# Moving the norm guard into spare PSUM columns and the image-prompt softmax subtraction from the Vector engine to GpSimd

A Trainium2 kernel in raw Bass, reviewed for correctness before it was run.

## The reference

~~~python
import numpy as np
import jax
import jax.numpy as jnp
def _softmax(x, axis=-1):
    return jax.nn.softmax(x, axis=axis)
def _gelu(x):
    return jax.nn.gelu(x, approximate=True)
def _silu(x):
    return jax.nn.silu(x)
def _sigmoid(x):
    return jax.nn.sigmoid(x)
def _layernorm(x, axis=-1, eps=1e-05):
    m = jnp.mean(x, axis=axis, keepdims=True)
    v = jnp.var(x, axis=axis, keepdims=True)
    return (x - m) / jnp.sqrt(v + eps)
def _scatter_add(tgt, idx, src, axis=0):
    return tgt.at[idx].add(src)
def _segment_sum(src, seg, n):
    return jax.ops.segment_sum(src, seg, n)
kernel_name = 'mk_xattn_seq_d1_seqx_r4_8824ba'
def setup_inputs(seed: int=0):
    np.random.seed(seed)
    _w = jnp.asarray
    def _rec_inputs():
        import jax
        import jax.numpy as jnp
        _rk = jax.random.key(seed)
        x = -0.000719 + 1.001 * jax.random.normal(jax.random.fold_in(_rk, 1), (8, 512, 320), jnp.float32)
        _lenS = 512 - jax.random.randint(jax.random.fold_in(_rk, 7), (8,), 0, max(1, 512 // 4) + 1, jnp.int32)
        _lenS2 = 64 - jax.random.randint(jax.random.fold_in(_rk, 8), (8,), 0, max(1, 64 // 4) + 1, jnp.int32)
        _ctx_2048P = jax.random.normal(jax.random.fold_in(_rk, 11), (8, 16, 512), jnp.float32)
        _ctx_2048c = jax.random.dirichlet(jax.random.fold_in(_rk, 511), 0.3 * jnp.ones((16,), jnp.float32), (8, 64))
        _ctx_2048t = jnp.einsum('bsk,bkd->bsd', _ctx_2048c, _ctx_2048P)
        _ctx_2048t = _ctx_2048t * jax.lax.rsqrt(jnp.mean(jnp.square(_ctx_2048t)) + 1e-12) * 0.953939
        ctx_2048 = 0.00257118 + 0.99863 * (_ctx_2048t + 0.3 * jax.random.normal(jax.random.fold_in(_rk, 611), (8, 64, 512), jnp.float32))
        fside_S_0 = jax.random.uniform(jax.random.fold_in(_rk, 12), (512,), jnp.float32, 0.0, 0.999706)
        return (x, ctx_2048, fside_S_0)
    x, ctx_2048, fside_S_0 = _rec_inputs()
    def _L0_xattn_setup():
        import jax, jax.numpy as jnp
        import numpy as np
        HEADS = 20
        NUM_TOKENS = 4
        IP_SCALE = 1.0
        SEM_SCALE = 0.5
        RESCALE = 1.0
        EPS = 1e-12
        def _l2norm(x, axis=-1):
            n = jnp.sqrt(jnp.sum(x * x, axis=axis, keepdims=True))
            return x / jnp.maximum(n, EPS)
        key = jax.random.key(seed)
        ks = jax.random.split(key, 10)
        B, S, C = (2, 256, 320)
        T, E = (81, 512)
        inp = {'hidden_states': jax.random.normal(ks[0], (B, S, C), jnp.float32), 'encoder_hidden_states': jax.random.normal(ks[1], (B, T, E), jnp.float32), 'spatial_mask': jax.random.uniform(ks[2], (S,), jnp.float32), 'W_q': jax.random.normal(ks[3], (C, C), jnp.float32) * C ** (-0.5), 'W_k': jax.random.normal(ks[4], (E, C), jnp.float32) * E ** (-0.5), 'W_v': jax.random.normal(ks[5], (E, C), jnp.float32) * E ** (-0.5), 'W_k_ip': jax.random.normal(ks[6], (E, C), jnp.float32) * E ** (-0.5), 'W_v_ip': jax.random.normal(ks[7], (E, C), jnp.float32) * E ** (-0.5), 'W_out': jax.random.normal(ks[8], (C, C), jnp.float32) * C ** (-0.5), 'b_out': jnp.zeros((C,), jnp.float32)}
        return inp
    _L0_xattn_all = _L0_xattn_setup()
    _L0_xattn_in = {k: v for k, v in _L0_xattn_all.items() if k in ('W_q', 'W_k', 'W_v', 'W_k_ip', 'W_v_ip', 'W_out', 'b_out')}
    del _L0_xattn_all
    return {'x': x, 'ctx_2048': ctx_2048, 'fside_S_0': fside_S_0, 'L0_xattn_W_q': _L0_xattn_in['W_q'], 'L0_xattn_W_k': _L0_xattn_in['W_k'], 'L0_xattn_W_v': _L0_xattn_in['W_v'], 'L0_xattn_W_k_ip': _L0_xattn_in['W_k_ip'], 'L0_xattn_W_v_ip': _L0_xattn_in['W_v_ip'], 'L0_xattn_W_out': _L0_xattn_in['W_out'], 'L0_xattn_b_out': _L0_xattn_in['b_out']}
def reference(x, ctx_2048, fside_S_0, L0_xattn_W_q, L0_xattn_W_k, L0_xattn_W_v, L0_xattn_W_k_ip, L0_xattn_W_v_ip, L0_xattn_W_out, L0_xattn_b_out):
    import jax
    import jax.numpy as jnp
    def _L0_xattn_ref(hidden_states, encoder_hidden_states, spatial_mask, W_q, W_k, W_v, W_k_ip, W_v_ip, W_out, b_out):
        import jax, jax.numpy as jnp
        import numpy as np
        HEADS = 20
        NUM_TOKENS = 4
        IP_SCALE = 1.0
        SEM_SCALE = 0.5
        RESCALE = 1.0
        EPS = 1e-12
        def _l2norm(x, axis=-1):
            n = jnp.sqrt(jnp.sum(x * x, axis=axis, keepdims=True))
            return x / jnp.maximum(n, EPS)
        B, S, C = hidden_states.shape
        H = HEADS
        Dh = C // H
        attn_scale = Dh ** (-0.5)
        residual = hidden_states
        text_ehs = encoder_hidden_states[:, :-NUM_TOKENS]
        ip_ehs = encoder_hidden_states[:, -NUM_TOKENS:]
        def heads(x):
            return x.reshape(B, -1, H, Dh).transpose(0, 2, 1, 3)
        q = heads(hidden_states @ W_q)
        k_t = heads(text_ehs @ W_k)
        v_t = heads(text_ehs @ W_v)
        scores_t = jnp.einsum('bhsd,bhtd->bhst', q, k_t) * attn_scale
        probs_t = jax.nn.softmax(scores_t, axis=-1)
        text_out = jnp.einsum('bhst,bhtd->bhsd', probs_t, v_t)
        text_out = text_out.transpose(0, 2, 1, 3).reshape(B, S, C)
        k_ip = heads(ip_ehs @ W_k_ip)
        v_ip = heads(ip_ehs @ W_v_ip)
        attn_scores = jnp.einsum('bhsd,bhnd->bhsn', q, k_ip) * attn_scale
        qsem = jnp.einsum('bhst,bte->bhse', probs_t, text_ehs)
        qsem = _l2norm(qsem)
        ip_n = _l2norm(ip_ehs)
        sem = jnp.einsum('bhse,bne->bhsn', qsem, ip_n)
        sem = jax.lax.stop_gradient(sem)
        fused = attn_scores + SEM_SCALE * sem
        probs_ip = jax.nn.softmax(fused, axis=-1)
        probs_ip = probs_ip * spatial_mask[None, None, :, None]
        ip_out = jnp.einsum('bhsn,bhnd->bhsd', probs_ip, v_ip)
        ip_out = ip_out.transpose(0, 2, 1, 3).reshape(B, S, C)
        out = text_out + IP_SCALE * ip_out
        out = out @ W_out + b_out
        out = out + residual
        return out / RESCALE
    x = _L0_xattn_ref(x, ctx_2048, fside_S_0, L0_xattn_W_q, L0_xattn_W_k, L0_xattn_W_v, L0_xattn_W_k_ip, L0_xattn_W_v_ip, L0_xattn_W_out, L0_xattn_b_out)
    return x
_drawn_inputs = setup_inputs
def setup_inputs(seed=0):
    import zlib
    import numpy as np
    out = dict(_drawn_inputs(seed))
    spreads = {'L0_xattn_b_out': (0.0, 0.1)}
    factors = {}
    for name, (base, spread) in spreads.items():
        noise = np.random.default_rng([zlib.crc32(name.encode()), seed]).standard_normal(out[name].shape)
        drawn = base * np.exp(spread * noise) if base else spread * noise
        out[name] = jnp.asarray(drawn.astype(out[name].dtype))
    for name, factor in factors.items():
        out[name] = (out[name] * factor).astype(out[name].dtype)
    return out
~~~

## The kernel before

This version passed the check below.

Parts that the change does not touch are left out, as marked.

~~~python
import math
from contextlib import ExitStack
import concourse.bass as bass
from concourse import mybir
F32 = mybir.dt.float32
F32R = mybir.dt.float32r
ALU = mybir.AluOpType
ACT = mybir.ActivationFunctionType
AX_X = mybir.AxisListType.X
P = 128
HEADS = 20
NIP = 4
SEM_SCALE = 0.5
EPS = 1e-12
GROUP = 4
DMA = 16
class Batch:
    def __init__(self, number=None, step=None, place=0):
        self.number, self.step, self.place = number, step, place
        self.parity = (number if step is None else 1 + place) % 2
    def count(self, per_batch, extra):
        if self.step is None:
            return self.number * per_batch + extra
        return self.step * (2 * per_batch) + ((1 + self.place) * per_batch + extra)
    def has(self, per_batch, extra, end):
        return self.step is not None or 0 <= self.number * per_batch + extra < end
    def slot(self, per_batch, extra, ring):
# ... lines 28 to 31 left out
def xattn_kernel(nc, x, ctx_tokens, ip_mask, w_q, w_k, w_v, w_k_ip, w_v_ip, w_out, b_out, out):
    B, S, C = x.shape
    _, TOK, E = ctx_tokens.shape
    T = TOK - NIP
    D = C // HEADS
    SCALE = D ** -0.5
    TILES = S // P
    HALVES = TILES // 2
    HALF = 2 * P
    GROUPS = HEADS // GROUP
    UNITS = TILES * GROUPS
    GROWS = GROUP * D
    EC = E // P
    QC = -(-C // P)
    QROWS = [min(P, C - P * m) for m in range(QC)]
    PAIRS = B // 2
    TABW = TOK + D + 1
    FINW = NIP + D + 1
    ALL_UNITS, ALL_TILES, ALL_HALVES = B * UNITS, B * TILES, B * HALVES
    XRING, YRING, SRING = 4, TILES, TILES
    ERING, TRING = 5, 4
    SLEAD, LEAD, TLEAD = 4, 3, 2
    HPC = P // D
    IPROWS = HEADS * NIP
    KM_STEPS, GV_STEPS = GROUPS, 6
    assert TOK * 2 == P and C == 2 * P + 64 and GROWS * 2 == P and B == 8 and TILES == 4
    es = ExitStack()
    with es:
        def sb(name, shape, dt=F32):
            return es.enter_context(nc.sbuf_tensor(name, shape, dt))
        def pb(name, shape):
            return es.enter_context(nc.psum_tensor(name, shape, F32))
        def sem(name):
            return es.enter_context(nc.semaphore(name))
# ... lines 66 to 89 left out
        group_mask = sb("group_mask", [P, GROUP])
        neg_half = sb("neg_half", [P, HEADS])
        ctxT, ctxM = (
            place_ctxT[:, EC * B * TOK * n:EC * B * TOK * (n + 1)].rearrange("p (c t) -> p c t", c=EC) for n in range(2))
        ipn = sb("ipn", [B * NIP, E])
        ip_sq = sb("ip_sq", [B * NIP, E])
        ip_ss = sb("ip_ss", [B * NIP, 1])
        ip_ssc = sb("ip_ssc", [B * NIP, 1])
        ip_rn = sb("ip_rn", [B * NIP, 1])
        ktok = sb("ktok", [P, 2, GROUPS, B * TOK], F32R)
        g_sb = sb("g_sb", [P, PAIRS, TOK])
        v_sb = again(place_ctx, PAIRS, C)
        vip_bd = again(place_ctx, QC, B * HPC * NIP)
        u_sb = again(place_w, 5, C)
        u_nat = again(place_ctxT, B, C)
        u_all = sb("u_all", [P, B, 2, C], F32R)
        wv_hi, wv_lo, wk_hi, wk_lo = (
            u_all[:].rearrange("p b s c -> p (b s c)")[:, EC * C * n:EC * C * (n + 1)].rearrange("p (c n) -> p c n", c=EC)
            for n in range(4))
        km = sb("km", [P, 2, GROUPS, 2, GROUP * TOK], F32R)
        ctx_hi = km[:, 1].rearrange("p g s t -> p (g s t)")[:, 0:EC * B * TOK].rearrange("p (c t) -> p c t", c=EC)
        ctx_lo = sb("ctx_lo", [P, EC, B * TOK], F32R)
        tab = sb("tab", [P, 2, HEADS, TABW])
        xh = sb("xh", [P, QC, HALF], F32R)
        xl = sb("xl", [P, QC - 1, HALF], F32R)
        qs = sb("qs", [P, 2, GROUPS, HALF], F32R)
        negmax = sb("negmax", [P, ERING, GROUP])
        e_sb = sb("e_sb", [P, ERING, GROUP * TOK])
        eT = again(place_w, TRING, 2 * P)
        junk = again(place_ctxT, 2, GROUP, TOK)
        quad = sb("quad", [P, 2, HEADS])
        sip = sb("sip", [P, SRING, HEADS, NIP])
        fin = again(place_ctxT, 2, HEADS, FINW)
        guard = sb("guard", [P, 2, HEADS])
        quadc = sb("quadc", [P, 2, HEADS])
        rsum = sb("rsum", [P, 2, HEADS])
        lnq = sb("lnq", [P, 2, HEADS])
        rnorm = sb("rnorm", [P, 2, HEADS])
        semn = sb("semn", [P, 2, HEADS, NIP])
        fused = sb("fused", [P, 2, HEADS, NIP])
        ipmax = sb("ipmax", [P, 2, HEADS])
        ipd = sb("ipd", [P, 2, HEADS, NIP])
        ipe = sb("ipe", [P, 2, HEADS, NIP])
        ipsum = sb("ipsum", [P, 2, HEADS])
        iprec = sb("iprec", [P, 2, HEADS])
        ipw = sb("ipw", [P, 2, HEADS])
        pip = sb("pip", [P, 2, HEADS, NIP])
        attn = again(place_w, 2, C)
        attnT = sb("attnT", [P, 4 * P], F32R)
        attnT_low = sb("attnT_low", [P, 3 * P], F32R)
        y_sb = again(place_w, YRING, C)
        sc_ps = pb("sc_ps", [P, 2, 512])
        et_ps = pb("et_ps", [P, 2, 512])
        gv_ps = pb("gv_ps", [P, 2, 512])
        mi_ps = pb("mi_ps", [P, 2, 512])
        BANKS = [sc_ps[:, 0, :], sc_ps[:, 1, :], et_ps[:, 0, :], et_ps[:, 1, :], gv_ps[:, 0, :], gv_ps[:, 1, :]]
        in_ctx, in_wk, in_wq, in_wv = [sem(f"in_ctx{q}") for q in range(PAIRS)], sem("in_wk"), sem("in_wq"), sem("in_wv")
        in_wkip, in_wvip, in_wo, in_ip = sem("in_wkip"), sem("in_wvip"), sem("in_wo"), sem("in_ip")
        in_bias, in_mask = sem("in_bias"), sem("in_mask")
        in_x = [sem(f"in_x{n}") for n in range(XRING)]
        y_stored = [sem(f"y_stored{n}") for n in range(YRING)]
        consts_step, ident_made, consts_made, zeros_made = (
            sem("consts_step"), sem("ident_made"), sem("consts_made"), sem("zeros_made"))
        pre_ctxT, pre_k, pre_v, pre_ipn, pre_g, pre_vip, pre_u = (
            sem(f"pre_{n}") for n in ("ctxT", "k", "v", "ipn", "g", "vip", "u"))
        ctxT_act, ctxT_dve, ctxM_text, ctxM_made = (
            sem("ctxT_act"), sem("ctxT_dve"), sem("ctxM_text"), sem("ctxM_made"))
        ip_step, ip_rn_made, ipn_made = sem("ip_step"), sem("ip_rn_made"), sem("ipn_made")
        k_hi, k_lo, v_copied, g_copied, vip_made = (
            sem("k_hi"), sem("k_lo"), sem("v_copied"), sem("g_copied"), sem("vip_made"))
        wo_hi_made, wo_lo_made, u_lo_made = sem("wo_hi_made"), sem("wo_lo_made"), sem("u_lo_made")
        u_hi_made = sem("u_hi_made")
        ctx_hi_made, ctx_lo_made = sem("ctx_hi_made"), sem("ctx_lo_made")
        wv_hi_made, wv_lo_made, wk_hi_made, wk_lo_made = sem("wv_hi_made"), sem("wv_lo_made"), sem("wk_hi_made"), sem("wk_lo_made")
        u_copied, u_placed, wq_hi_made, wq_lo_made = (
            sem("u_copied"), sem("u_placed"), sem("wq_hi_made"), sem("wq_lo_made"))
        xT_done, xT_hi, xT_lo = sem("xT_done"), sem("xT_hi"), sem("xT_lo")
        q_done, q_hi, q_lo = sem("q_done"), sem("q_hi"), sem("q_lo")
        xb_made = sem("xb_made")
        pool_turn = sem("pool_turn")
        km_made, tab_made = sem("km_made"), sem("tab_made")
        scores_done, max_done, exp_done = sem("scores_done"), sem("max_done"), sem("exp_done")
        eT_done, eT_copied = sem("eT_done"), sem("eT_copied")
        gv_done, quad_done, fin_copied = sem("gv_done"), sem("quad_done"), sem("fin_copied")
        guard_made, quadc_made, rsum_made = sem("guard_made"), sem("quadc_made"), sem("rsum_made")
        lnq_made = sem("lnq_made")
        rnorm_made, semn_made, fused_made = sem("rnorm_made"), sem("semn_made"), sem("fused_made")
        attn_made, ipmax_made, ipd_made, ipe_made = (
            sem("attn_made"), sem("ipmax_made"), sem("ipd_made"), sem("ipe_made"))
        ipsum_made, iprec_made, ipw_made, pip_made = (
            sem("ipsum_made"), sem("iprec_made"), sem("ipw_made"), sem("pip_made"))
# ... lines 181 to 183 left out
        LAST_ATTN, LAST_IP, LAST_OUT = BANKS[0], BANKS[1][:, 0:P], BANKS[2][:, 0:C]
# ... lines 185 to 188 left out
        MISC_SLOTS = {0: ("x", 0), 1: ("o", 1), 2: ("x", 1), 3: ("q", 0), 4: ("at", 0),
                      5: ("q", 1), 6: ("o", 0), 8: ("q", 2), 9: ("at", 1)}
        MISC_ORDER = list(MISC_SLOTS.values())
        TASK_TILE = {("o", 1): -3, ("at", 0): -2, ("o", 0): -2, ("at", 1): -1}
        FIRST_BANK = {("x", 0): 0, ("x", 1): 1, ("q", 0): 0, ("q", 1): 1, ("q", 2): 0}
        def misc_bank(batch, half, kind, n):
            if batch.number == 0 and half == -1:
                return FIRST_BANK[kind, n]
            return (9 * half + MISC_ORDER.index((kind, n))) % 2
        def bank_released(batch, half, kind, n):
            if batch.number == 0 and half == -1:
                return (q_lo, 1) if (kind, n) == ("q", 2) else None
            at = 9 * half + MISC_ORDER.index((kind, n)) - 2
            while True:
                hh, (k, m) = at // 9, MISC_ORDER[at % 9]
                if k in "xq":
                    if batch.has(HALVES, hh + 1, ALL_HALVES):
                        if k == "x":
                            return xT_lo, batch.count(2 * HALVES, 2 * (hh + 1) + m + 1)
                        return q_lo, batch.count(3 * HALVES, 3 * (hh + 1) + m + 1)
                else:
                    t = 2 * hh + TASK_TILE[k, m]
                    if batch.has(TILES, t, ALL_TILES):
                        return (attnT_lo if k == "at" else y_made), batch.count(TILES, t + 1)
                at -= 2
                if batch.step is None and 2 * batch.number + at // 9 < -1:
                    return None
        def misc_task(batch, at):
            h, hu = divmod(at, UNITS // HALVES)
            kind, n = MISC_SLOTS.get(hu, ("", 0))
            if kind in ("x", "q") and batch.has(HALVES, h + 1, ALL_HALVES):
                return kind, n, h, None
            if batch.number == B and 2 * h + TASK_TILE.get((kind, n), 0) == -1:
                return "", 0, 0, None
            if kind in ("at", "o") and batch.has(TILES, 2 * h + TASK_TILE[kind, n], ALL_TILES):
                return kind, n, h, 2 * h + TASK_TILE[kind, n]
            return "", 0, 0, None
        K_BANKS, U_BANKS = (5, 4, 3), (3, 4, 5, 3, 4)
        U_SLOT = 10
        LOOP_STEPS = (B - 2) // 2
# ... lines 229 to 237 left out
        def _(sp):
# ... lines 239 to 252 left out
            load_square(wo, w_out, in_wo)
            sp.dma_start(bias_all[:], b_out.rearrange("(a c) -> a c", a=1).to_broadcast([P, C])).then_inc(in_bias, DMA)
            sp.dma_start(mask_sb[:], ip_mask.rearrange("(t p) -> p t", p=P)).then_inc(in_mask, DMA)
            for half in range(1, XRING):
# ... lines 257 to 282 left out
        def _(pool):
# ... lines 284 to 306 left out
            pool.wait_ge(ip_rn_made, 1)
            for par in range(2):
                for r in range(2):
                    g.memset(tab[64 * r:64 * r + T, par, r::2, TABW - 1:TABW], 1.0).then_inc(zeros_made, 1)
                    pool.wait_ge(zeros_made, 3 + 2 * par + r)
            def km_step(batch, c):
                cols = batch.count(TOK, 0)
                g.tensor_tensor(
                    km[:, batch.parity, c].rearrange("p s (j t) -> p s j t", t=TOK),
                    ktok[:, :, c, bass.ds(cols, TOK)].unsqueeze(2).to_broadcast([P, 2, GROUP, TOK]),
                    group_mask[:].unsqueeze(1).unsqueeze(3).to_broadcast([P, 2, GROUP, TOK]),
                    ALU.mult).then_inc(km_made, 1)
            def tab_step(batch, n):
# ... lines 320 to 323 left out
                if n < 4:
                    h0 = 10 * (n // 2) + r
                    g.tensor_copy(tab[rows, batch.parity, h0:h0 + 9:2, 0:TOK],
                                  g_sb[src:src + T, pair, :].unsqueeze(1).to_broadcast([T, 5, TOK])
                                  if isinstance(pair, int) else
                                  g_sb[src:src + T, bass.ds(pair, 1), :].to_broadcast([T, 5, TOK])).then_inc(tab_made, 1)
                else:
                    v = v_sb[src:src + T, bass.ds(pair, 1), :].rearrange("p a (h d) -> p (a h) d", d=D)
# ... lines 332 to 334 left out
            def add_bias(batch, half):
                slot, _ = batch.slot(HALVES, half, XRING)
                pool.wait_ge(xT_done, batch.count(2 * HALVES, 2 * half + 2))
                g.tensor_tensor(x_nat[:, slot], x_nat[:, slot],
                                bias_all[:].unsqueeze(1).to_broadcast([P, 2, C]), ALU.add).then_inc(xb_made, 1)
            pool.wait_ge(zeros_made, 6)
            pool.wait_ge(g_copied, 2)
# ... lines 342 to 355 left out
            def builds(batch, s, part):
                if not batch.has(1, 1, B):
                    return
                to = nxt(batch)
                k = 2 * s + part
                if k == 0 and batch.number == 0:
                    pool.wait_ge(v_copied, PAIRS)
                if k == 0 and batch.has(1, -1, B):
                    pool.wait_ge(scores_done, batch.count(UNITS, 0))
                    pool.wait_ge(gv_done, batch.count(UNITS, 0))
                for c in ((0,), (1,), (2,), (3,), (4,), (), (), ())[k]:
                    km_step(to, c)
                if k in (5, 7):
                    pool.wait_ge(fused_made, batch.count(TILES, s))
                    pool.sem_inc(pool_turn, 1)
                for n in ((), (), (), (), (), (0, 1), (2, 3), (4, 5))[k]:
                    tab_step(to, n)
            def tile(batch, s):
                builds(batch, s, 0)
                if batch.has(TILES, s - 1, ALL_TILES):
                    n, par = batch.count(TILES, s), (s - 1) % 2
                    pool.wait_ge(rsum_made, n)
                    g.tensor_tensor(attn[:, par].rearrange("p (h d) -> p h d", d=D), fin[:, par, :, NIP:NIP + D],
                                    rsum[:, par].unsqueeze(2).to_broadcast([P, HEADS, D]), ALU.mult).then_inc(attn_made, 1)
                if batch.has(TILES, s - 2, ALL_TILES):
                    par2, st = s % 2, (s - 2) % TILES
                    pool.wait_ge(iprec_made, batch.count(TILES, s - 1))
                    pool.sem_inc(pool_turn, 1)
                    g.tensor_scalar(ipw[:, par2], iprec[:, par2], mask_sb[:, st:st + 1], None, ALU.mult).then_inc(ipw_made, 1)
                    pool.wait_ge(ipw_made, batch.count(TILES, s - 1))
                    g.tensor_tensor(pip[:, par2], ipe[:, par2],
                                    ipw[:, par2].unsqueeze(2).to_broadcast([P, HEADS, NIP]), ALU.mult).then_inc(pip_made, 1)
                if batch.has(TILES, s - 1, ALL_TILES):
                    pool.wait_ge(rnorm_made, n)
                    g.tensor_tensor(semn[:, par], fin[:, par, :, 0:NIP],
                                    rnorm[:, par].unsqueeze(2).to_broadcast([P, HEADS, NIP]), ALU.mult).then_inc(semn_made, 1)
                    pool.wait_ge(semn_made, n)
                    g.tensor_tensor(fused[:, par], semn[:, par], sip[:, (s - 1) % SRING], ALU.add).then_inc(fused_made, 1)
                builds(batch, s, 1)
                if s % 2 == 1 and batch.has(HALVES, s // 2 + 1, ALL_HALVES):
                    add_bias(batch, s // 2 + 1)
            def body(batch):
                for s in range(TILES):
                    tile(batch, s)
            def drain(batch):
                for s in range(2):
                    tile(batch, s)
            run_batches(pool, body, body, drain)
        @block.scalar
        def _(act):
            nc.scalar.preload_act_table_set("natural_log_exp_and_others")
            def x_hi(batch, half, n):
                act.wait_ge(xT_done, batch.count(2 * HALVES, 2 * half + n + 1))
                ps = mi_ps[:, misc_bank(batch, half - 1, "x", n), :]
                if n == 0:
                    nc.scalar.copy(xh[:, 0:2, :], ps.rearrange("p (c t) -> p c t", c=2)).then_inc(xT_hi, 1)
                else:
                    nc.scalar.copy(xh[0:64, 2, :], ps[64:P, 0:HALF]).then_inc(xT_hi, 1)
            def q_high(batch, half, m):
                act.wait_ge(q_done, batch.count(3 * HALVES, 3 * half + m + 1))
                ps = mi_ps[:, misc_bank(batch, half - 1, "q", m), :]
                for a in range(QROWS[m] // 64):
                    last = nc.scalar.copy(qs[0:64, half % 2, 2 * m + a, :], ps[64 * a:64 * a + 64, 0:HALF])
                last.then_inc(q_hi, 1)
            def exps(batch, u):
                slot, bank = u % ERING, u % 2
                act.wait_ge(max_done, batch.count(UNITS, u + 1))
                for j in range(GROUP):
                    last = nc.scalar.activation(e_sb[:, slot, TOK * j:TOK * j + T], sc_ps[:, bank, TOK * j:TOK * j + T],
                                                ACT.Exp, bias=negmax[:, slot, j:j + 1])
                last.then_inc(exp_done, 1)
            def copy_fin(batch, u):
                s, c = divmod(u, GROUPS)
                act.wait_ge(quad_done, batch.count(UNITS, u + 1))
                ps = gv_ps[:, u % 2, 0:GROUP * TABW].rearrange("p (h w) -> p h w", w=TABW)
                nc.scalar.copy(fin[:, s % 2, GROUP * c:GROUP * c + GROUP, :], ps[:, :, TOK - NIP:TABW]).then_inc(fin_copied, 1)
            def copy_eT(batch, u):
# ... lines 433 to 478 left out
            def slot(batch, u):
                s, j = divmod(u, GROUPS)
                before, par, n = batch.has(TILES, s - 1, ALL_TILES), (s - 1) % 2, batch.count(TILES, s)
                if batch.has(UNITS, u - 2, ALL_UNITS):
                    copy_fin(batch, u - 2)
                kind, m, h, t = misc_task(batch, u - 1)
# ... lines 485 to 488 left out
                if kind == "at":
# ... lines 490 to 493 left out
                    nc.scalar.copy(attnT[0:IPROWS, 3 * P:4 * P], ps[0:IPROWS, 3 * P:4 * P]).then_inc(attnT_hi, 1)
                if j == 3 and before:
                    act.wait_ge(quadc_made, n)
                    nc.scalar.activation(lnq[:, par], quadc[:, par], ACT.Ln).then_inc(lnq_made, 1)
                if batch.has(UNITS, u + LEAD, ALL_UNITS):
                    exps(batch, u + LEAD)
                if j == 3 and before:
                    act.wait_ge(lnq_made, n)
                    nc.scalar.activation(rnorm[:, par], lnq[:, par], ACT.Exp, scale=-0.5).then_inc(rnorm_made, 1)
                if batch.has(UNITS, u + TLEAD, ALL_UNITS):
                    copy_eT(batch, u + TLEAD)
                if j == 0 and batch.has(TILES, s - 2, ALL_TILES):
                    act.wait_ge(ipd_made, batch.count(TILES, s - 1))
                    nc.scalar.activation(ipe[:, s % 2], ipd[:, s % 2], ACT.Exp).then_inc(ipe_made, 1)
                if batch.number == 0 and 0 <= u - U_SLOT < B:
                    if u == U_SLOT:
                        act.wait_ge(u_placed, 3 * B * DMA)
# ... lines 511 to 524 left out
        def _(dve):
# ... lines 526 to 529 left out
            def x_low(batch, half, n):
                dve.wait_ge(xT_hi, batch.count(2 * HALVES, 2 * half + n + 1))
                ps = mi_ps[:, misc_bank(batch, half - 1, "x", n), :]
                if n == 0:
                    v.tensor_tensor(xl[:], ps.rearrange("p (c t) -> p c t", c=2), xh[:, 0:2, :].bitcast(F32),
                                    ALU.subtract).then_inc(xT_lo, 1)
                else:
                    v.tensor_tensor(xh[64:P, 2, :], ps[64:P, 0:HALF], xh[0:64, 2, :].bitcast(F32),
                                    ALU.subtract).then_inc(xT_lo, 1)
            def q_low(batch, half, m):
                dve.wait_ge(q_hi, batch.count(3 * HALVES, 3 * half + m + 1))
                ps = mi_ps[:, misc_bank(batch, half - 1, "q", m), :]
                for a in range(QROWS[m] // 64):
                    c = 2 * m + a
                    last = v.tensor_tensor(qs[64:P, half % 2, c, :], ps[64 * a:64 * a + 64, 0:HALF],
                                           qs[0:64, half % 2, c, :].bitcast(F32), ALU.subtract)
                last.then_inc(q_lo, 1)
            def maxima(batch, u):
# ... lines 548 to 552 left out
            def quadratic(batch, u):
                s, c = divmod(u, GROUPS)
                dve.wait_ge(gv_done, batch.count(UNITS, u + 1))
                for j in range(GROUP):
                    h = GROUP * c + j
                    last = v.tensor_tensor_reduce(
                        out=junk[:, u % 2, j, 0:T], in0=gv_ps[:, u % 2, TABW * j:TABW * j + T],
                        in1=e_sb[:, u % ERING, TOK * j:TOK * j + T], scale=1.0, scalar=0.0,
                        op0=ALU.mult, op1=ALU.add, accum_out=quad[:, s % 2, h:h + 1])
# ... lines 562 to 578 left out
            dve.wait_ge(ctx_hi_made, 1)
            v.tensor_tensor(ctx_lo[:], ctxT, ctx_hi.bitcast(F32), ALU.subtract).then_inc(ctx_lo_made, 1)
            dve.wait_ge(wv_hi_made, 1)
            v.tensor_tensor(wv_lo, wv, wv_hi.bitcast(F32), ALU.subtract).then_inc(wv_lo_made, 1)
            dve.wait_ge(wk_hi_made, 1)
            v.tensor_tensor(wk_lo, wk, wk_hi.bitcast(F32), ALU.subtract).then_inc(wk_lo_made, 1)
            dve.wait_ge(wq_hi_made, 1)
            v.tensor_tensor(wq_lo[:], wq_nat[:], wq_hi[:].bitcast(F32), ALU.subtract).then_inc(wq_lo_made, 1)
            dve.wait_ge(pre_g, 1)
            for r in range(2):
# ... lines 589 to 591 left out
            dve.wait_ge(wo_hi_made, 1)
            v.tensor_tensor(wo_parts[:, 1], wo[:], wo_parts[:, 0].bitcast(F32), ALU.subtract).then_inc(wo_lo_made, 1)
            for m in range(QC):
                for a in range(QROWS[m] // 64):
                    for half in range(2):
                        c = 2 * m + a
                        dve.wait_ge(k_hi, 2 * c + 2)
                        v.scalar_tensor_tensor(out=ktok[64 * half:64 * half + 64, 1, c, :],
                                               in0=BANKS[K_BANKS[m]][64 * a:64 * a + 64, :], scalar=SCALE,
                                               in1=ktok[64 * half:64 * half + 64, 0, c, :].bitcast(F32),
                                               op0=ALU.mult, op1=ALU.subtract).then_inc(k_lo, 1)
                if m == 1:
                    q_low(Batch(0), 0, 0)
# ... lines 605 to 609 left out
            for m in range(QC):
                hp = QROWS[m] // D
                rows = QROWS[m]
                v.tensor_tensor(
                    vip_bd[0:rows, m, 0:B * hp * NIP].rearrange("p (b h n) -> p b h n", h=hp, n=NIP),
                    BANKS[5][0:rows, 32 * m:32 * m + 32].rearrange("p (b n) -> p b n", n=NIP).unsqueeze(2)
                    .to_broadcast([rows, B, hp, NIP]),
                    head_of_row[0:rows, 0:hp].unsqueeze(1).unsqueeze(3).to_broadcast([rows, B, hp, NIP]),
                    ALU.mult).then_inc(vip_made, 1)
            maxima(Batch(0), 2)
            def attnT_lows(batch, bank, t):
                dve.wait_ge(attnT_hi, batch.count(TILES, t + 1))
                ps = mi_ps[:, bank, :]
                v.tensor_tensor(attnT_low[:, 0:2 * P], ps[:, 0:2 * P], attnT[:, 0:2 * P].bitcast(F32), ALU.subtract)
                v.tensor_tensor(attnT[64:P, 2 * P:3 * P], ps[0:64, 2 * P:3 * P], attnT[0:64, 2 * P:3 * P].bitcast(F32),
                                ALU.subtract)
                v.tensor_tensor(attnT_low[0:IPROWS, 2 * P:3 * P], ps[0:IPROWS, 3 * P:4 * P],
                                attnT[0:IPROWS, 3 * P:4 * P].bitcast(F32), ALU.subtract).then_inc(attnT_lo, 1)
            def add_residual(batch, bank, t):
                slot, _ = batch.slot(HALVES, t // 2, XRING)
                dve.wait_ge(out_done, batch.count(TILES, t + 1))
                dve.wait_ge(xb_made, batch.count(HALVES, t // 2 + 1))
                if batch.has(TILES, t - YRING, ALL_TILES):
                    dve.wait_ge(y_stored[t % YRING], batch.count(DMA, DMA * (t // TILES + 1)))
                product = LAST_OUT if bank is None else mi_ps[:, bank, 0:C]
                v.tensor_tensor(y_sb[:, t % YRING], product, x_nat[:, slot, t % 2], ALU.add).then_inc(y_made, 1)
            def slot(batch, u):
                s, j = divmod(u, GROUPS)
                par, n = (s - 1) % 2, batch.count(TILES, s)
                par2, n2 = s % 2, batch.count(TILES, s - 1)
                before, before2 = batch.has(TILES, s - 1, ALL_TILES), batch.has(TILES, s - 2, ALL_TILES)
                if batch.has(UNITS, u + LEAD, ALL_UNITS):
                    maxima(batch, u + LEAD)
                if j == 0 and before2:
                    dve.wait_ge(ipmax_made, n2)
                    v.tensor_tensor(ipd[:, par2], fused[:, par2], ipmax[:, par2].unsqueeze(2).to_broadcast([P, HEADS, NIP]),
                                    ALU.subtract).then_inc(ipd_made, 1)
                if j == 1 and before2:
                    dve.wait_ge(ipe_made, n2)
                    v.tensor_reduce(ipsum[:, par2], ipe[:, par2], AX_X, ALU.add).then_inc(ipsum_made, 1)
                if j == 2 and before2:
                    dve.wait_ge(ipsum_made, n2)
                    v.reciprocal(iprec[:, par2], ipsum[:, par2]).then_inc(iprec_made, 1)
                if j == 2 and before:
                    dve.wait_ge(fin_copied, batch.count(UNITS, GROUPS * s))
                    ssum = fin[:, par, :, FINW - 1]
                    v.reciprocal(rsum[:, par], ssum).then_inc(rsum_made, 1)
                    v.scalar_tensor_tensor(out=guard[:, par], in0=ssum, scalar=EPS * EPS, in1=ssum,
                                           op0=ALU.mult, op1=ALU.mult).then_inc(guard_made, 1)
                kind, m, h, t = misc_task(batch, u - 2)
                if kind == "o":
                    add_residual(batch, misc_bank(batch, h, "o", m), t)
                kind, m, h, t = misc_task(batch, u - 1)
                if kind == "x" and m == 1:
                    x_low(batch, h + 1, m)
                if batch.has(UNITS, u - 1, ALL_UNITS):
                    quadratic(batch, u - 1)
                if j == 2 and before:
                    dve.wait_ge(guard_made, n)
                    v.tensor_tensor(quadc[:, par], quad[:, par], guard[:, par], ALU.max).then_inc(quadc_made, 1)
                if j == 4 and before:
                    dve.wait_ge(fused_made, n)
                    v.tensor_reduce(ipmax[:, par], fused[:, par], AX_X, ALU.max).then_inc(ipmax_made, 1)
                kind, m, h, t = misc_task(batch, u - 1)
                if kind == "x" and m == 0:
                    x_low(batch, h + 1, m)
                if kind == "q":
                    q_low(batch, h + 1, m)
                if batch.number == 0 and 0 <= u - U_SLOT - 1 < B:
                    k = u - U_SLOT - 1
                    dve.wait_ge(u_hi_made, k + 1)
                    v.tensor_tensor(u_all[0:IPROWS, k, 1], u_nat[0:IPROWS, k], u_all[0:IPROWS, k, 0].bitcast(F32),
                                    ALU.subtract).then_inc(u_lo_made, 1)
                if kind == "at":
                    attnT_lows(batch, misc_bank(batch, h, "at", m), t)
# ... lines 685 to 687 left out
            def drain(batch):
                for u in range(2 * GROUPS - 2):
                    slot(batch, u)
                dve.wait_ge(last_hi, 1)
                v.tensor_tensor(last_attnT_low[:, 0:2 * P], LAST_ATTN[:, 0:2 * P], last_attnT[:, 0:2 * P].bitcast(F32), ALU.subtract)
                v.tensor_tensor(last_attnT[64:P, 2 * P:3 * P], LAST_ATTN[0:64, 2 * P:3 * P], last_attnT[0:64, 2 * P:3 * P].bitcast(F32),
                                ALU.subtract).then_inc(last_lo, 1)
                slot(batch, 2 * GROUPS - 2)
                dve.wait_ge(last_hi, 2)
                v.tensor_tensor(last_attnT_low[0:IPROWS, 2 * P:3 * P], LAST_IP[0:IPROWS],
                                last_attnT[0:IPROWS, 3 * P:4 * P].bitcast(F32), ALU.subtract).then_inc(last_lo, 1)
                add_residual(batch, None, -1)
            run_batches(dve, body, body, drain)
        @block.tensor
        def _(pe):
# ... lines 703 to 732 left out
            def scores(batch, u):
                s, c = divmod(u % UNITS, GROUPS)
                parity = (batch.parity + u // UNITS) % 2
                half = u // UNITS * HALVES + s // 2
                if batch.has(UNITS, u - 2, ALL_UNITS):
                    pe.wait_ge(exp_done, batch.count(UNITS, u - 1))
                if s == 0:
                    pe.wait_ge(km_made, batch.count(KM_STEPS, KM_STEPS * (u // UNITS) + c + 1))
                if s % 2 == 0 and c % 2 == 0:
                    pe.wait_ge(q_lo, batch.count(3 * HALVES, 3 * half + c // 2 + 1))
                q = qs[:, half % 2, c, P * (s % 2):P * (s % 2) + P]
# ... lines 744 to 746 left out
            def e_transposes(batch, u):
                pe.wait_ge(exp_done, batch.count(UNITS, u + 1))
                if batch.has(UNITS, u - 2, ALL_UNITS):
                    pe.wait_ge(eT_copied, batch.count(UNITS, u - 1))
                for r in range(2):
                    last = tr(et_ps[:, u % 2, P * r:P * r + P], e_sb[:, u % ERING, P * r:P * r + P], ident[:])
                last.then_inc(eT_done, 1)
            def table_products(batch, u):
                s, c = divmod(u, GROUPS)
                pe.wait_ge(eT_copied, batch.count(UNITS, u + 1))
                if batch.has(UNITS, u - 2, ALL_UNITS):
                    pe.wait_ge(fin_copied, batch.count(UNITS, u - 1))
                if u == 0:
                    pe.wait_ge(tab_made, batch.count(GV_STEPS, GV_STEPS))
                for r in range(2):
                    h = GROUP * c + 2 * r
                    last = mm(gv_ps[:, u % 2, 2 * TABW * r:2 * TABW * r + 2 * TABW], eT[:, u % TRING, P * r:P * r + P],
                              tab[:, batch.parity, h:h + 2, :].rearrange("p h w -> p (h w)"), start=True, stop=True)
                last.then_inc(gv_done, 1)
            def attn_transposes(batch, h, n, t):
                par = t % 2
                pe.wait_ge(attn_made, batch.count(TILES, t + 1))
                pe.wait_ge(pip_made, batch.count(TILES, t + 1))
# ... lines 770 to 773 left out
                for c in range(QC):
                    tr(ps[0:QROWS[c], P * c:P * c + P], attn[:, par, P * c:P * c + QROWS[c]], ident[:])
                tr(ps[0:IPROWS, 3 * P:4 * P], pip[:, par].rearrange("p h n -> p (h n)"), ident[:]).then_inc(attnT_done, 1)
            def out_project(batch, h, n, t, part):
                ps = mi_ps[:, misc_bank(batch, h, "o", n), 0:C]
# ... lines 779 to 797 left out
            def last_attn_transposes():
                par = (TILES - 1) % 2
                pe.wait_ge(attn_made, B * TILES)
                for c in range(QC):
                    last = tr(LAST_ATTN[0:QROWS[c], P * c:P * c + P], attn[:, par, P * c:P * c + QROWS[c]], ident[:])
                last.then_inc(last_done, 1)
            def last_products(batch):
                n, par = B * TILES, (TILES - 1) % 2
                steps = out_steps(batch, -1, last_attnT, last_attnT_low)
                pe.wait_ge(last_lo, 1)
                for k in range(len(steps) - 3):
                    mm(LAST_OUT, steps[k][0], steps[k][1], start=k == 0, stop=False)
                pe.wait_ge(pip_made, n)
                tr(LAST_IP[0:IPROWS], pip[:, par].rearrange("p h n -> p (h n)"), ident[:]).then_inc(last_done, 1)
                pe.wait_ge(last_lo, 2)
                for k in range(len(steps) - 3, len(steps)):
# ... lines 814 to 835 left out
            def v_product(q, bank):
# ... lines 837 to 839 left out
                for n, (cc, ww) in enumerate(steps):
                    if q == 0 and n == EC:
                        pe.wait_ge(ctx_lo_made, 1)
                    if q == 0 and n == 2 * EC:
                        pe.wait_ge(wv_lo_made, 1)
                    last = mm(bank[:, 0:C], cc, ww, start=n == 0, stop=n == len(steps) - 1)
# ... lines 846 to 897 left out
            def slot(batch, u):
                if batch.has(UNITS, u + TLEAD, ALL_UNITS):
                    e_transposes(batch, u + TLEAD)
                if batch.has(UNITS, u + SLEAD, ALL_UNITS):
# ... lines 902 to 932 left out
_INS = ["x", "ctx_2048", "fside_S_0", "L0_xattn_W_q", "L0_xattn_W_k", "L0_xattn_W_v",
        "L0_xattn_W_k_ip", "L0_xattn_W_v_ip", "L0_xattn_W_out", "L0_xattn_b_out"]
def kernel(**inputs):
# ... lines 936 to 940 left out
    for name in _INS:
        a = _np.ascontiguousarray(inputs[name])
        arrays[f"in_{name}"] = a
        args.append(nc.dram_tensor(f"in_{name}", a.shape, mybir.dt.from_np(a.dtype), kind="ExternalInput").ap())
    out = nc.dram_tensor("out", inputs["x"].shape, F32, kind="ExternalOutput").ap()
# ... lines 946 to 950 left out
~~~

## The change

The change lightens the Vector engine and its use of the SBUF read interface it shares with GpSimd. The `guard` term, which bounds the squared norm from below, moves from its own SBUF tensor into the unused last `HEADS` columns of the two `gv_ps` banks, so the `quadc` maximum reads only one operand from SBUF. The subtraction that forms `ipd` moves to GpSimd, at the end of `tile`, where it runs as soon as `ipmax_made` reports the maximum. ScalarE still consumes `ipd` through `ipd_made`, with the same counts.

~~~diff
--- before.py
+++ after.py
@@ -119,9 +119,8 @@
         junk = again(place_ctxT, 2, GROUP, TOK)
         quad = sb("quad", [P, 2, HEADS])
         sip = sb("sip", [P, SRING, HEADS, NIP])
         fin = again(place_ctxT, 2, HEADS, FINW)
-        guard = sb("guard", [P, 2, HEADS])
         quadc = sb("quadc", [P, 2, HEADS])
         rsum = sb("rsum", [P, 2, HEADS])
         lnq = sb("lnq", [P, 2, HEADS])
         rnorm = sb("rnorm", [P, 2, HEADS])
@@ -141,8 +140,9 @@
         sc_ps = pb("sc_ps", [P, 2, 512])
         et_ps = pb("et_ps", [P, 2, 512])
         gv_ps = pb("gv_ps", [P, 2, 512])
         mi_ps = pb("mi_ps", [P, 2, 512])
+        guard = gv_ps[:, :, 512 - HEADS:512]
         BANKS = [sc_ps[:, 0, :], sc_ps[:, 1, :], et_ps[:, 0, :], et_ps[:, 1, :], gv_ps[:, 0, :], gv_ps[:, 1, :]]
         in_ctx, in_wk, in_wq, in_wv = [sem(f"in_ctx{q}") for q in range(PAIRS)], sem("in_wk"), sem("in_wq"), sem("in_wv")
         in_wkip, in_wvip, in_wo, in_ip = sem("in_wkip"), sem("in_wvip"), sem("in_wo"), sem("in_ip")
         in_bias, in_mask = sem("in_bias"), sem("in_mask")
@@ -393,8 +393,12 @@
                     g.tensor_tensor(fused[:, par], semn[:, par], sip[:, (s - 1) % SRING], ALU.add).then_inc(fused_made, 1)
                 builds(batch, s, 1)
                 if s % 2 == 1 and batch.has(HALVES, s // 2 + 1, ALL_HALVES):
                     add_bias(batch, s // 2 + 1)
+                if batch.has(TILES, s - 1, ALL_TILES):
+                    pool.wait_ge(ipmax_made, n)
+                    g.tensor_tensor(ipd[:, par], fused[:, par], ipmax[:, par].unsqueeze(2).to_broadcast([P, HEADS, NIP]),
+                                    ALU.subtract).then_inc(ipd_made, 1)
             def body(batch):
                 for s in range(TILES):
                     tile(batch, s)
             def drain(batch):
@@ -639,12 +643,8 @@
                 par2, n2 = s % 2, batch.count(TILES, s - 1)
                 before, before2 = batch.has(TILES, s - 1, ALL_TILES), batch.has(TILES, s - 2, ALL_TILES)
                 if batch.has(UNITS, u + LEAD, ALL_UNITS):
                     maxima(batch, u + LEAD)
-                if j == 0 and before2:
-                    dve.wait_ge(ipmax_made, n2)
-                    v.tensor_tensor(ipd[:, par2], fused[:, par2], ipmax[:, par2].unsqueeze(2).to_broadcast([P, HEADS, NIP]),
-                                    ALU.subtract).then_inc(ipd_made, 1)
                 if j == 1 and before2:
                     dve.wait_ge(ipe_made, n2)
                     v.tensor_reduce(ipsum[:, par2], ipe[:, par2], AX_X, ALU.add).then_inc(ipsum_made, 1)
                 if j == 2 and before2:
~~~

## The check

The check is the build for the chip, then a run in the instruction-level simulator with its race detector on. The run must end, and the outputs must be finite and agree with the reference within bounds. The ways it can end:

A. it passes
B. a data race: two accesses to the same memory (SBUF, PSUM or DRAM) that nothing orders, a PSUM bank conflict among them
C. a semaphore race: a wait that different increments can meet, or an increment or clear that is not ordered with a wait and can change what the wait sees
D. deadlock or hang: instructions wait on each other for ever, whether the build finds the cycle, the simulator stops, or the run times out
E. NaN or inf turns up in an output or on the way
F. wrong values: finite, but they differ from the reference by more than the check allows
G. a read of memory that was never written or still holds another tile's data, or an access out of bounds
H. the build refuses the kernel: no space, an operand or instruction that the hardware rules do not allow, or a check of the builder such as low-precision accumulation
I. the chip stops the program with an error

## The review, before the run

**`guard` in `gv_ps`, the riskiest place.** `TABW` = 64+16+1 = 81, so the table products fill columns 0..323 of a bank. `guard` takes 492..511, so no bytes overlap. The Trainium skill's PSUM page, however, states that two engines may not touch the same bank and 32-partition quadrant at once, even at disjoint columns and even when both only read. All these accesses span 128 partitions, so they need ordering by bank.

At Vector slot u = 5s+2 the write goes to bank `par = (s - 1) % 2`. The product of unit 5s+1 goes to bank (5s+1)%2 = (s+1)%2, which is the same bank for every s. For s=1, guard is in bank 0 and unit 6 is in bank 0.

- Before the write, the Vector engine waits on `fin_copied` ≥ 5s. Its last `gv_done` wait, from `quadratic(5s)` in the previous slot, covers units up to 5s. The wait for unit 5s+1 belongs to `quadratic(batch, u - 1)`, which comes later in the same slot.
- `table_products(5s+1)` waits on `eT_copied` and `pe.wait_ge(fin_copied, batch.count(UNITS, u - 1))`, which is again 5s. The same ScalarE copy therefore releases both the TensorE write and the `rsum`, `guard` pair.
- `maxima(5s+5)` waits for scores that TensorE issues near the start of its slot 5s+1. The visible slot order does not put the table product before them. No other visible wait covers unit 5s+1.

A TensorE write and a Vector write therefore meet in one bank with nothing between them. For s=1 these are unit 6 and the guard of tile 0.

The read has a second hole. `quadratic(5s+1)` raises `quad_done`, which releases `copy_fin(5s+1)`, a ScalarE read of bank `par`. The Vector engine goes on to `quadc`, which reads `guard[:, par]` in that bank. That read is unordered against the copy and against the product of unit 5s+3, which `fin_copied` releases. The old code serialises Vector and ScalarE on this bank through `quad_done`; the new accesses lie outside that handover.

**Data in the guard columns.** A `start=True` matmul clears written-bits but not data, and Vector reads ignore the bits. The guard value would survive. `guard_made` orders the write before the read.

**Operands.** `guard` is written as fp32. `quadc` has one PSUM input and one SBUF input, which is allowed. `guard[:, par]` is [128, 20]. GpSimd touches no PSUM operand.

**`ipd` on GpSimd.** `ipmax_made` ≥ n, with n = `batch.count(TILES, s)`, is tile s-1. The wait also covers `fused`, since `ipmax` waits on `fused_made`. Tiles 0..31 give 32 increments. The last comes in drain tile 0, and drain tile 1 is excluded by `batch.has`.

**Reuse of `ipd`, `ipmax`, `fused`.**
- `ipd` for tile s-1 overwrites s-3. GpSimd already waited for `iprec_made` of s-3, which follows `ipsum` and `ipe_made`, so ScalarE has read the old values.
- `ipmax` is rewritten after the Vector engine waited for `ipe_made` of s-3, which follows `ipd_made`.
- `fused` is rewritten two tiles later, after the same chain. This is safe.

**Deadlock.** GpSimd now stalls at the end of tile s until Vector slot 5s+4. That slot needs `fused` of s-1, made earlier in the same GpSimd tile, and scores up to unit 5s+7. For s=3 this is the next batch's group 2; all its `km` steps finish by tile 2. The next batch's table steps finish before the stall in tile 3. `add_bias` precedes the stall. ScalarE needs `ipd` only at slot 5(s+1). No cycle appears.

**Semaphores.** `ipd_made` and `ipmax_made` each keep one producer.

**Numerics.** The arithmetic is unchanged.

The least trustworthy line is `guard = gv_ps[:, :, 512 - HEADS:512]`.

A 9%, B 83%, C 1%, D 3%, E 1%, F 1%, G 1%, H 1%, I 0%.

Forecast: B.

## The result

The version failed with a data race.

~~~text
PsumBankConflict: PSUM bank conflict (core 0): DVE WRITE(gv_ps) and the earlier PE WRITE(gv_ps) both use PSUM bank 4, partitions 0-31, and nothing orders them: the earlier instruction is PE instruction #255 and engine DVE is only synchronized with PE instructions through #253. Two engines may not access one 2048-byte PSUM bank within the same 32-partition quadrant at the same time, reads included and whether or not their bytes overlap (here partitions 0-127 on PE and 0-127 on DVE): the bank is one single-ported RAM per partition and the hardware does not arbitrate. On trn2 the NEFF runs to completion and NRT reports TRAINIUM_NC_ERROR_TYPE_PSUM_COLLISION (NRT_EXEC_COMPLETED_WITH_ERR, code 1004), a colliding read can return corrupted data and a colliding Activation or DVE write is mostly dropped; measured for every pairing of a PE write, an Activation read or write and a DVE read or write in one block, clean across quadrants and across banks. Order the two with a semaphore wait, or put them on different banks. (neuron-cc's scheduler fences such pairs, in a pass concourse does not run; Tile serializes the accesses to each PSUM bank.)
Prior Instruction I-3604 :  PE Matmult out=[dt.float32@gv_ps_set+162:[[1024, 128], [1, 162]]] in=[dt.float32@tab_set+486:[[3240, 128], [1, 162]], dt.float32@place_w_set+2240:[[5120, 128], [1, 128]]] start_tensor_calc=True stop_tensor_calc=True tile_size=(128, 128) tile_position=(0, 0)  update:S[gv_done]++1
Current Instruction I-2123 : DVE TensorScalarPtr out=[dt.float32@gv_ps_set+492:[[1024, 128], [1, 20]]] in=[dt.float32@place_ctxT_set+3092:[[4096, 128], [21, 20]], 0.000000000000000000000001, dt.float32@place_ctxT_set+3092:[[4096, 128], [21, 20]]] op0=AluOpType.mult reverse0=False op1=AluOpType.mult reverse1=False apply_transpose=False is_tensor_scalar_addr=False is_scalar_tensor_tensor=True is_tensor_tensor_scan=False negate_second_output=False  update:S[guard_made]++1
~~~

## The repair

A later version passed the same check. Against the failing version:

~~~diff
--- before.py
+++ after.py
@@ -114,18 +114,19 @@
         xl = sb("xl", [P, QC - 1, HALF], F32R)
         qs = sb("qs", [P, 2, GROUPS, HALF], F32R)
         negmax = sb("negmax", [P, ERING, GROUP])
         e_sb = sb("e_sb", [P, ERING, GROUP * TOK])
         eT = again(place_w, TRING, 2 * P)
         junk = again(place_ctxT, 2, GROUP, TOK)
         quad = sb("quad", [P, 2, HEADS])
         sip = sb("sip", [P, SRING, HEADS, NIP])
         fin = again(place_ctxT, 2, HEADS, FINW)
+        guard = sb("guard", [P, 2, HEADS])
         quadc = sb("quadc", [P, 2, HEADS])
         rsum = sb("rsum", [P, 2, HEADS])
         lnq = sb("lnq", [P, 2, HEADS])
         rnorm = sb("rnorm", [P, 2, HEADS])
         semn = sb("semn", [P, 2, HEADS, NIP])
         fused = sb("fused", [P, 2, HEADS, NIP])
         ipmax = sb("ipmax", [P, 2, HEADS])
         ipd = sb("ipd", [P, 2, HEADS, NIP])
         ipe = sb("ipe", [P, 2, HEADS, NIP])
@@ -135,19 +136,18 @@
         pip = sb("pip", [P, 2, HEADS, NIP])
         attn = again(place_w, 2, C)
         attnT = sb("attnT", [P, 4 * P], F32R)
         attnT_low = sb("attnT_low", [P, 3 * P], F32R)
         y_sb = again(place_w, YRING, C)
         sc_ps = pb("sc_ps", [P, 2, 512])
         et_ps = pb("et_ps", [P, 2, 512])
         gv_ps = pb("gv_ps", [P, 2, 512])
         mi_ps = pb("mi_ps", [P, 2, 512])
-        guard = gv_ps[:, :, 512 - HEADS:512]
         BANKS = [sc_ps[:, 0, :], sc_ps[:, 1, :], et_ps[:, 0, :], et_ps[:, 1, :], gv_ps[:, 0, :], gv_ps[:, 1, :]]
         in_ctx, in_wk, in_wq, in_wv = [sem(f"in_ctx{q}") for q in range(PAIRS)], sem("in_wk"), sem("in_wq"), sem("in_wv")
         in_wkip, in_wvip, in_wo, in_ip = sem("in_wkip"), sem("in_wvip"), sem("in_wo"), sem("in_ip")
         in_bias, in_mask = sem("in_bias"), sem("in_mask")
         in_x = [sem(f"in_x{n}") for n in range(XRING)]
         y_stored = [sem(f"y_stored{n}") for n in range(YRING)]
         consts_step, ident_made, consts_made, zeros_made = (
             sem("consts_step"), sem("ident_made"), sem("consts_made"), sem("zeros_made"))
         pre_ctxT, pre_k, pre_v, pre_ipn, pre_g, pre_vip, pre_u = (
@@ -361,18 +361,21 @@
                 if k == 0 and batch.number == 0:
                     pool.wait_ge(v_copied, PAIRS)
                 if k == 0 and batch.has(1, -1, B):
                     pool.wait_ge(scores_done, batch.count(UNITS, 0))
                     pool.wait_ge(gv_done, batch.count(UNITS, 0))
                 for c in ((0,), (1,), (2,), (3,), (4,), (), (), ())[k]:
                     km_step(to, c)
                 if k in (5, 7):
                     pool.wait_ge(fused_made, batch.count(TILES, s))
+                    pool.sem_inc(pool_turn, 1)
+                if k == 6:
+                    pool.wait_ge(ipd_made, batch.count(TILES, s - 1))
                     pool.sem_inc(pool_turn, 1)
                 for n in ((), (), (), (), (), (0, 1), (2, 3), (4, 5))[k]:
                     tab_step(to, n)
             def tile(batch, s):
                 builds(batch, s, 0)
                 if batch.has(TILES, s - 1, ALL_TILES):
                     n, par = batch.count(TILES, s), (s - 1) % 2
                     pool.wait_ge(rsum_made, n)
                     g.tensor_tensor(attn[:, par].rearrange("p (h d) -> p h d", d=D), fin[:, par, :, NIP:NIP + D],
@@ -641,38 +644,38 @@
                 s, j = divmod(u, GROUPS)
                 par, n = (s - 1) % 2, batch.count(TILES, s)
                 par2, n2 = s % 2, batch.count(TILES, s - 1)
                 before, before2 = batch.has(TILES, s - 1, ALL_TILES), batch.has(TILES, s - 2, ALL_TILES)
                 if batch.has(UNITS, u + LEAD, ALL_UNITS):
                     maxima(batch, u + LEAD)
                 if j == 1 and before2:
                     dve.wait_ge(ipe_made, n2)
                     v.tensor_reduce(ipsum[:, par2], ipe[:, par2], AX_X, ALU.add).then_inc(ipsum_made, 1)
+                if j == 2 and before:
+                    dve.wait_ge(fin_copied, batch.count(UNITS, GROUPS * s))
+                    ssum = fin[:, par, :, FINW - 1]
+                    v.scalar_tensor_tensor(out=guard[:, par], in0=ssum, scalar=EPS * EPS, in1=ssum,
+                                           op0=ALU.mult, op1=ALU.mult).then_inc(guard_made, 1)
                 if j == 2 and before2:
                     dve.wait_ge(ipsum_made, n2)
                     v.reciprocal(iprec[:, par2], ipsum[:, par2]).then_inc(iprec_made, 1)
                 if j == 2 and before:
-                    dve.wait_ge(fin_copied, batch.count(UNITS, GROUPS * s))
-                    ssum = fin[:, par, :, FINW - 1]
+                    dve.wait_ge(guard_made, n)
+                    v.tensor_tensor(quadc[:, par], quad[:, par], guard[:, par], ALU.max).then_inc(quadc_made, 1)
                     v.reciprocal(rsum[:, par], ssum).then_inc(rsum_made, 1)
-                    v.scalar_tensor_tensor(out=guard[:, par], in0=ssum, scalar=EPS * EPS, in1=ssum,
-                                           op0=ALU.mult, op1=ALU.mult).then_inc(guard_made, 1)
                 kind, m, h, t = misc_task(batch, u - 2)
                 if kind == "o":
                     add_residual(batch, misc_bank(batch, h, "o", m), t)
                 kind, m, h, t = misc_task(batch, u - 1)
                 if kind == "x" and m == 1:
                     x_low(batch, h + 1, m)
                 if batch.has(UNITS, u - 1, ALL_UNITS):
                     quadratic(batch, u - 1)
-                if j == 2 and before:
-                    dve.wait_ge(guard_made, n)
-                    v.tensor_tensor(quadc[:, par], quad[:, par], guard[:, par], ALU.max).then_inc(quadc_made, 1)
                 if j == 4 and before:
                     dve.wait_ge(fused_made, n)
                     v.tensor_reduce(ipmax[:, par], fused[:, par], AX_X, ALU.max).then_inc(ipmax_made, 1)
                 kind, m, h, t = misc_task(batch, u - 1)
                 if kind == "x" and m == 0:
                     x_low(batch, h + 1, m)
                 if kind == "q":
                     q_low(batch, h + 1, m)
                 if batch.number == 0 and 0 <= u - U_SLOT - 1 < B:
~~~

## Which parts matter

Each of these was run through the same check:

- the repair without its part at lines 370 to 370 (from `pool.sem_inc(pool_turn, 1)`) of the failing version: failed with a data race ("RaceCondition: Serialization hazard (Pool instruction with Q7 core 4 reading SBUF partitions 64-79 then Pool instruction with Q7 core 0 reading SBUF partitions 64-79): the earlier instruction is Pool instruction #49 and engine Pool is only synchronized with Pool instructions through #48 when the current instruction issues; two Q7 cores both reading, or both writing, the same 16 SBUF partitions at the same time can corrupt data and hang the Pool engine (seen on trn2 hardware). Make the Pool engine wait for the earlier instruction's completion before it is")
- the repair without its part at lines 654 to 658 (from `dve.wait_ge(fin_copied, batch.count(UNITS, GROUPS * s))`) of the failing version: failed with a data race ("RaceCondition: Single-core race (core 0) / WRITE(guard) without proper synchronization with prior op WRITE(guard) which is DVE instruction #112, but this WRITE is only synchronized with DVE instructions through #97. / Prior Instruction I-2128 : DVE TensorScalarPtr wait:S[fin_copied]>=5 out=[dt.float32@guard_set:[[40, 128], [1, 20]]] in=[dt.float32@place_ctxT_set+3092:[[4096, 128], [21, 20]], 0.000000000000000000000001, dt.float32@place_ctxT_set+3092:[[4096, 128], [21, 20]]] op0=AluOpType.mult reverse0=False op1=AluOpType.mult reverse1=False apply_transpo")
- the repair without its part at lines 667 to 669 (from `if j == 2 and before:`) of the failing version: failed with a data race ("RaceCondition: Single-core race (core 0) / WRITE(quadc) without proper synchronization with prior op WRITE(quadc) which is DVE instruction #113, but this WRITE is only synchronized with DVE instructions through #112. / Prior Instruction I-2130 : DVE TensorTensor wait:S[guard_made]>=1 out=[dt.float32@quadc_set:[[40, 128], [1, 20]]] in=[dt.float32@quad_set:[[40, 128], [1, 20]], dt.float32@guard_set:[[40, 128], [1, 20]]] op=AluOpType.max  update:S[quadc_made]++1")
- only the part of the repair at lines 123 to 123 (from `quadc = sb("quadc", [P, 2, HEADS])`) of the failing version: failed with a data race, as before
- only the part of the repair at lines 370 to 370 (from `pool.sem_inc(pool_turn, 1)`) of the failing version: failed with a data race, as before
- only the part of the repair at lines 650 to 650 (from `if j == 2 and before2:`) of the failing version: failed with a data race, as before

## Why

**The fault.** `guard = gv_ps[:, :, 512 - HEADS:512]` puts a Vector scratch value in the banks that the table products fill. The bytes are disjoint: the products use columns 0 to 323, `guard` uses 492 to 511. A PSUM bank is shared by bank and quadrant, however, not by byte.

At Vector slot u = 5s+2, `guard[:, par]` is written with `par = (s - 1) % 2`. Unit 5s+1 goes to bank `u % 2` = (s+1) % 2, the same bank. Both sides wait for the same thing:

- Vector: `dve.wait_ge(fin_copied, batch.count(UNITS, GROUPS * s))`, which is 5s.
- TensorE: `pe.wait_ge(fin_copied, batch.count(UNITS, u - 1))`, which for u = 5s+1 is also 5s.

One ScalarE copy can therefore release both. Vector's wait on `gv_done` for unit 5s+1 comes only in `quadratic(batch, u - 1)`, later in the same slot.

The message fits. The Vector output `gv_ps_set+492` is half 0, bank 4. The matmul output `gv_ps_set+162` starts at 2 * `TABW`, so it is the r = 1 product, the one carrying `gv_done`. Vector is synchronized through #253; the product is #255. Half 0 means an odd s, 1 or 3. The `eT` operand offset 2240 fits s = 1 (unit 6: ring slot 2, r = 1) if `again` hands out `place_w` in order after the 1600 elements of `u_sb`; that code is not printed.

**What cures it.** Two lines belong together: `guard = sb("guard", [P, 2, HEADS])` comes back and the `gv_ps` alias goes. No `guard` access is then left in the bank, which is a cure and not a silencing. The SBUF line alone failed as before, which fits the later alias still rebinding the name.

**A second fault behind the first.** The new `if k == 6:` block has nothing to do with PSUM, but it is needed. Without it the repair fails with the Q7 hazard: core 4, then core 0, reading partitions 64-79. In `builds`, k = 2s + part, so k = 6 opens tile 3. The moved `ipd` subtraction ends tile 2, so it now runs just before `tab_step` 2 and 3. A `tab_step` reads from `src` and writes to `rows`, so its cores can read another core's partitions. `pool.wait_ge(ipd_made, batch.count(TILES, s - 1))` waits for exactly that subtraction. The failing version has the same order and no such wait, so it very probably held this race too. The tool stopped earlier. That the message's Pool #49 is `ipd` is inferred from the wait that removes it.

**The reordering on the Vector engine.** The repair also moves `guard` and `quadc` earlier. Leaving out lines 654 to 658 keeps the old `guard` instruction beside the new one, and leaving out 667 to 669 does the same for `quadc`. Those runs report two unordered writes of `guard` and of `quadc`. They show that the pieces of the move go together, not that the move cures the conflict. Line 650 alone failed as before. The original kernel passed with SBUF `guard` in the old order.

The smallest repair suggested is SBUF `guard`, no alias, the `k == 6` block, and the old Vector order (not run).

**Not settled:** whether the later `quadc` read would also have collided, and whether the `sem_inc` after the new wait is needed besides the wait.

## On a chip

Yes, whenever the two writes overlap in time. The Trainium skill's PSUM page measures a TensorE write against a VectorE write in one bank and quadrant, disjoint columns included (that pairing on one host only), as raising `PSUM_COLLISION`, with the VectorE write mostly dropped, so `quadc` could take stale bank contents as its lower bound. How often the overlap would occur in this kernel is not shown.

## The review in hindsight

The forecast was right, and so were the place and the mechanism. The step that decided it was setting the two `fin_copied` counts side by side: "The same ScalarE copy therefore releases both the TensorE write and the `rsum`, `guard` pair." The tool then named a TensorE write and a Vector write in `gv_ps`, as forecast.

There is one real flaw. The part "`ipd` on GpSimd" checked the `ipmax_made` wait, its cover of `fused` and the number of increments, and the reuse part checked the buffers. Neither asked which Pool instruction now follows the subtraction. The run without the `k == 6` block shows a Q7 serialization race there. The code gave a hint: `if k in (5, 7):` puts a wait and a `pool_turn` increment before the `tab_step` calls. k = 6 had none, because its predecessor used to be the `tab_step` pair of k = 5. The moved subtraction now sits between them at the end of tile 2.

## What to carry to other kernels

Before placing scratch data in spare columns of a PSUM bank, list every engine's access to that bank and find a wait between each pair: disjoint columns do not help. Two engines released by the same semaphore value are not ordered against each other by that release. A first race can hide a second one in the same change.
